# A change to a kernel

A Trainium2 kernel in Tile for eight cores. Each change is traced through the code before it is run; then its result is given, and at the end why.

## The inputs

From the reference program:

~~~python
kernel_name = 'mk_conv_preact_d2_conv_nchw192_122339'
~~~

The reference program's inputs, by name, type and shape, before any split over the cores:

~~~text
x: bfloat16 [2, 192, 64, 64]
L0_conv_w_qkv: bfloat16 [576, 192]
L0_conv_b_qkv: bfloat16 [576]
L0_conv_w_dw: bfloat16 [576, 1, 3, 3]
L0_conv_b_dw: bfloat16 [576]
L0_conv_w_proj: bfloat16 [192, 192]
L0_conv_b_proj: bfloat16 [192]
L0_conv_temperature: bfloat16 [4, 1, 1]
L1_conv_ln_w: bfloat16 [192]
L1_conv_ln_b: bfloat16 [192]
L1_conv_Wq: bfloat16 [192, 192]
L1_conv_Wk: bfloat16 [192, 192]
L1_conv_Wv: bfloat16 [192, 192]
L1_conv_w1: bfloat16 [1]
L1_conv_w2: bfloat16 [1]
~~~

## The kernel

This version passes the check below. Parts that the changes do not touch are left out, as marked.

~~~python
import numpy as np
import ml_dtypes
import concourse.bass as bass
import concourse.tile as tile
from concourse import mybir
F32 = mybir.dt.float32
BF = mybir.dt.bfloat16
AF = mybir.ActivationFunctionType
ALU = mybir.AluOpType
PSUM = bass.MemoryType.PSUM
ET = mybir.EngineType
C = 192
HD = 48
N = 4096
HC = 96
QC = 1024
EPS = 1e-5
def input_shard_spec():
    return {
        "x": ("core_a", None, None, None),
        "L0_conv_temperature": (("core_b", "hbm"), None, None),
    }
# ... lines 23 to 43 left out
def kernel(tc, ins, outs):
    nc = tc.nc
    V, A, T, G, S = nc.vector, nc.scalar, nc.tensor, nc.gpsimd, nc.sync
# ... lines 47 to 56 left out
    with (
        tc.tile_pool(name="ld", bufs=1) as ld,
# ... lines 59 to 61 left out
    ):
        xs = ld.tile([HC, 2, N], BF, name="xs")
# ... lines 64 to 67 left out
        cb = ld.tile([128, 644], BF, name="cb")
        A.dma_start(out=cb[:], in_=cb_d[:])
# ... lines 70 to 72 left out
        DUP = cb[0:48, 194:322]
        wq_sb = ld.tile([HD, 3, C], BF, name="wq_sb")
        for t in range(3):
            A.dma_start(out=wq_sb[:, t, :], in_=inp["L0_conv_w_qkv"][bass.ds(hidx * HD + t * C, HD), :])
        G6 = ld.tile([HC, 4, 96], F32, name="G6")
        A.dma_start(out=G6[:].rearrange("p k c -> p (k c)"), in_=cf_d[:, 0:384])
        prm = ld.tile([HD, 27], BF, name="prm")
# ... lines 80 to 82 left out
        b24 = ld.tile([24, 128], BF, name="b24")
        G.memset(b24[:], 0.0)
        G.dma_start(out=b24[0:12, 0:48], in_=inp["L0_conv_b_qkv"].rearrange("(r p) -> r p", p=48))
        G.dma_start(out=b24[12:24, 0:48], in_=inp["L0_conv_b_dw"].rearrange("(r p) -> r p", p=48))
        tempb = ld.tile([128, 1], BF, name="tempb")
        A.dma_start(out=tempb[:], in_=inp["L0_conv_temperature"].rearrange("a b c -> (a b c)").partition_broadcast(128))
        wp_sb = ld.tile([HC, 2, C], BF, name="wp_sb")
        S.dma_start(out=wp_sb[:], in_=inp["L0_conv_w_proj"].rearrange("(a p) c -> p a c", a=2))
        bp_sb = ld.tile([HC, 2], BF, name="bp_sb")
        S.dma_start(out=bp_sb[:], in_=inp["L0_conv_b_proj"].rearrange("(a p) -> p a", a=2))
        bdv_sb = ld.tile([HD, 4], BF, name="bdv_sb")
        S.dma_start(out=bdv_sb[:], in_=inp["L0_conv_b_dw"][2 * C:3 * C].rearrange("(h p) -> p h", h=4))
        w1_sb = ld.tile([HC, 3, 2, C], BF, name="w1_sb")
        for i, nme in enumerate(("Wq", "Wk", "Wv")):
            S.dma_start(out=w1_sb[:, i], in_=inp["L1_conv_" + nme].rearrange("(a p) c -> p a c", a=2))
        lnb_row = ld.tile([HC, 2, C], BF, name="lnb_row")
        S.dma_start(out=lnb_row[:, 0, :], in_=inp["L1_conv_ln_w"].partition_broadcast(HC))
        S.dma_start(out=lnb_row[:, 1, :], in_=inp["L1_conv_ln_b"].partition_broadcast(HC))
        lnb_col = ld.tile([HC, 2], BF, name="lnb_col")
        S.dma_start(out=lnb_col[:], in_=inp["L1_conv_ln_b"].rearrange("(a p) -> p a", a=2))
        w12 = ld.tile([128, 2], BF, name="w12")
        S.dma_start(out=w12[:, 0:1], in_=inp["L1_conv_w1"].partition_broadcast(128))
        S.dma_start(out=w12[:, 1:2], in_=inp["L1_conv_w2"].partition_broadcast(128))
        bad = ld.tile([128, 1], F32, name="bad")
        flag = ld.tile([1, 1], mybir.dt.int32, name="flag")
        def run(slow):
            sbc = tc.tile_pool(name="sbs" if slow else "sb", bufs=1)
            sb = sbc.__enter__()
            psc = tc.tile_pool(name="ps", bufs=1, space=PSUM)
            ps = psc.__enter__()
            def mt(name):
                return ps.tile([128, 512], F32, tag="m", name=name, bufs=2)
            def at_(name):
                return ps.tile([128, 512], F32, tag="acc", name=name, bufs=2)
            def st(name):
                return ps.tile([128, 2, 512], F32, tag="S", name=name, bufs=2)
            def mm(out, lhsT, rhs, start=True, stop=True, **kw):
                T.matmul(out, lhsT, rhs, start=start, stop=stop, **kw)
            l0c = tc.tile_pool(name="l0", bufs=1)
            l0 = l0c.__enter__()
            l0rc = tc.tile_pool(name="l0r", bufs=2)
            l0r = l0rc.__enter__()
            qkp = l0.tile([128, 66, 66], BF, name="qkp")
            vC = l0.tile([112, 66, 64], BF, name="vC")
            vA = l0.tile([112, 66, 64], BF, name="vA")
            vsb = l0.tile([128, 32, 64], BF, name="vsb")
            qd = l0.tile([128, 4, 2, 512], BF, name="qd")
            kh = l0.tile([128, 4, 512], BF, name="kh")
            if slow:
                G.memset(bad[:], 0.0)
            warm = sb.tile([128, 512], BF, name="warm")
            V.memset(warm[:], 0.0)
            WTr = sb.tile([HC, 2, 256], BF, name="WTr")
            V.memset(WTr[:], 0.0)
            dgv = sb.tile([112, 6, HD], BF, name="dgv")
# ... lines 138 to 148 left out
            G.memset(vA[64:112, :, 63:64], 0.0)
            def warmup(k, name):
                p = st(name)
                for i in range(k):
                    mm(p[:, i % 2, :], warm[:, 0:128], warm[:])
            st0 = sb.tile([HC, 12, 6], F32, name="st0")
            sA = sb.tile([HC, 2, 2], F32, name="sA")
            junk = l0.tile([HC, 1024], BF, name="junk")
            D2 = cb[:, 418:420]
            cmask = sb.tile([128, 1], F32, name="cmask")
            G.tensor_copy(cmask[:], cb[:, 546:547])
            def bnA(q):
                V.bn_stats(st0[:, q, :], xs[:, 0, q * 512:(q + 1) * 512])
            def actA(q):
                sl = slice(q * 1024, (q + 1) * 1024)
                A.activation(junk[:], xs[:, 1, sl], AF.Identity, accum_out=sA[:, 0, q - 2:q - 1])
                A.activation(junk[:], xs[:, 1, sl], AF.Square, accum_out=sA[:, 1, q - 2:q - 1])
# ... lines 166 to 185 left out
            prmd = sb.tile([128, 33], F32, name="prmd")
# ... lines 187 to 191 left out
            dg = sb.tile([128, 9, 64], BF, name="dg")
# ... lines 193 to 200 left out
            absT = sb.tile([128, 1], F32, name="absT")
            tempf = sb.tile([128, 1], F32, name="tempf")
            V.tensor_copy(tempf[:], tempb[:])
            V.scalar_tensor_tensor(absT[:], tempf[:], -1.0, tempf[:], ALU.mult, ALU.max)
            biasq = sb.tile([128, 1], F32, name="biasq")
            biask = sb.tile([128, 1], F32, name="biask")
# ... lines 207 to 215 left out
            def group_fin(p, name):
                g = sb.tile([HC, 2, 2], F32, name=name + "_g")
                V.tensor_copy(g[:].rearrange("p a s -> p (a s)"), p[0:96, 0:4])
                var = sb.tile([HC, 2], F32, name=name + "_v")
                V.tensor_tensor(var[:], g[:, :, 0], g[:, :, 0], ALU.mult)
                V.tensor_tensor(var[:], g[:, :, 1], var[:], ALU.subtract)
                V.tensor_scalar(var[:], var[:], 0.0, EPS, ALU.max, ALU.add)
                A.activation(var[:], var[:], AF.Ln)
                r = sb.tile([HC, 2], F32, name=name + "_r")
                A.activation(r[:], var[:], AF.Exp, scale=-0.5)
                return g[:, :, 0], r
            mv = sb.tile([HC, 2, 2], F32, name="mv")
            mq = sb.tile([HC, 2], F32, name="mq")
            V.bn_aggr(mv[:, 1, :], st0[:, 8:12, :].rearrange("p q s -> p (q s)"))
            V.bn_aggr(mv[:, 0, :], st0[:, 0:8, :].rearrange("p q s -> p (q s)"))
            V.tensor_tensor(mq[:], mv[:, :, 0], mv[:, :, 0], ALU.mult)
            V.tensor_tensor(mv[:, :, 1], mq[:], mv[:, :, 1], ALU.add)
            pg = mt("pg0")
            for q in range(2):
                mm(pg[0:96, 2:4], G6[:, 2, :], sA[:, :, q], start=(q == 0), stop=False)
            mm(pg[0:96, 2:4], G6[:, 1, :], mv[:, 1, :], start=False, stop=True)
            mm(pg[0:96, 0:2], G6[:, 0, :], mv[:, 0, :])
            m0, r0 = group_fin(pg, "g0")
            warmup(8, "w2")
            WTs = sb.tile([HC, 2, 256], BF, name="WTs")
            V.tensor_scalar(WTs[:, 0, :], WTr[:, 0, :], r0[:, 0:1], None, ALU.mult)
            A.activation(WTs[:, 1, :], WTr[:, 1, :], AF.Identity, scale=r0[:, 1:2])
            mhl = sb.tile([HC, 2, 2], BF, name="mhl")
            V.tensor_copy(mhl[:, :, 0], m0)
            V.tensor_tensor(mhl[:, :, 1], m0, mhl[:, :, 0], ALU.subtract)
            pb = mt("pb")
            for a in range(2):
                mm(pb[:, 0:2], WTs[:, a, 0:128], mhl[:, a, :], start=(a == 0), stop=(a == 1))
            biasqk = sb.tile([128, 1], F32, name="biasqk")
            V.tensor_tensor(biasqk[0:64], prmd[0:64, 27:28], pb[0:64, 0:1], ALU.subtract)
            V.tensor_tensor(biasqk[64:128], prmd[64:128, 28:29], pb[64:128, 0:1], ALU.subtract)
            V.tensor_tensor(biasqk[:], biasqk[:], pb[:, 1:2], ALU.subtract)
            pbv = mt("pbv")
            for a in range(2):
                mm(pbv[:, 0:2], WTs[:, a, 128:256], mhl[:, a, :], start=(a == 0), stop=(a == 1))
            biasv = sb.tile([128, 1], F32, name="biasv")
            V.tensor_tensor(biasv[:], prmd[:, 29:30], pbv[:, 0:1], ALU.subtract)
            V.tensor_tensor(biasv[:], biasv[:], pbv[:, 1:2], ALU.subtract)
            def pre_qk(c, p=None, act=False):
                p = mt(f"pqk{c}")[:] if p is None else p
                for a in range(2):
                    mm(p, WTs[:, a, 0:128], xs[:, a, c * 512:(c + 1) * 512], start=(a == 0), stop=(a == 1))
                o, i_ = qkp[:, 1 + 8 * c:9 + 8 * c, 1:65], p.rearrange("p (r w) -> p r w", r=8)
                if act:
                    A.activation(o, i_, AF.Identity, bias=biasqk[:])
                else:
                    V.tensor_scalar(o, i_, biasqk[:], None, ALU.add)
            def pre_v(c, p=None):
                p = mt(f"pv{c}")[:] if p is None else p
                for a in range(2):
                    mm(p, WTs[:, a, 128:256], xs[:, a, c * 512:(c + 1) * 512], start=(a == 0), stop=(a == 1))
                r0_, r1_ = 1 + 8 * c, 9 + 8 * c
                if c < 3:
                    A.activation(vC[0:64, r0_:r1_, :], p[0:64, :].rearrange("p (r w) -> p r w", r=8), AF.Identity, bias=biasv[0:64])
                else:
                    V.tensor_scalar(vC[0:64, r0_:r1_, :], p[0:64, :].rearrange("p (r w) -> p r w", r=8), biasv[0:64], None, ALU.add)
                G.tensor_copy(vC[64:112, r0_ - 1:r1_ - 1, :], vC[0:48, r0_:r1_, :])
                G.tensor_copy(vA[0:64, r0_:r1_, 1:64], vC[0:64, r0_:r1_, 0:63])
                G.tensor_copy(vA[64:112, r0_:r1_, 0:63], vC[0:48, r0_:r1_, 1:64])
            dws = {}
            def dw_taps(i, ks, mk=mt):
                if 0 in ks:
                    dws[i] = (mk(f"dq{i}"), mk(f"dk{i}"))
                pq, pk = dws[i]
                for k in ks:
                    dy, dx = k // 3, k % 3
                    for c in range(2):
                        r = (2 * i + c) * 8 + dy
                        for (pp_, p0) in ((pq, 0), (pk, 64)):
                            mm(pp_[64 * c:64 * c + 64, :], dg[p0:p0 + 64, k, :], qkp[p0:p0 + 64, r:r + 8, dx:dx + 64],
                               start=(k == 0), stop=(k == 8))
            def dw_ev(i):
                pq, pk = dws.pop(i)
                qr = l0r.tile([128, 512], BF, name="qr")
                kr = l0r.tile([128, 512], BF, name="kr")
                if i == 0:
                    A.activation(kr[:], pk[:], AF.Identity, bias=biask[:])
                V.tensor_scalar(qr[:], pq[:], biasq[:], None, ALU.add)
                if i > 0:
                    V.tensor_scalar(kr[:], pk[:], biask[:], None, ALU.add)
                sq = l0r.tile([128, 2, 512], BF, name="sq")
                V.tensor_tensor(sq[:, 0, :], qr[:], qr[:], ALU.mult)
                if i == 0:
                    A.activation(sq[:, 1, :], kr[:], AF.Square)
                else:
                    V.tensor_tensor(sq[:, 1, :], kr[:], kr[:], ALU.mult)
                dws[i] = (qr, kr, sq)
            def dw_norm(i):
                qr, kr, sq = dws[i]
                pn = mt(f"pn{i}")
                for w in range(2):
                    for t in range(4):
                        o = w * 8 + t * 2
                        mm(pn[:, o:o + 2], sq[0:112, w, t * 128:(t + 1) * 128], M2)
                rn = l0r.tile([128, 16], F32, name="rn")
                V.tensor_scalar(rn[:], pn[:, 0:16], 1e-24, None, ALU.max)
                dws[i] = (qr, kr, rn)
            def dw_rn(i):
                qr, kr, rn = dws[i]
                A.activation(rn[:], rn[:], AF.Ln, scale=float(2 ** 24))
                A.activation(rn[:], rn[:], AF.Exp, scale=-0.5)
                V.tensor_scalar(rn[:, 0:8], rn[:, 0:8], float(2 ** 12), None, ALU.mult)
                V.tensor_scalar(rn[:, 8:16], rn[:, 8:16], float(2 ** 12), tempf[:], ALU.mult, ALU.mult)
                R = l0r.tile([128, 16, 64], BF, name="R")
                V.tensor_copy(R[:, 8:16], rn[:, 8:16].unsqueeze(2).to_broadcast([128, 8, 64]))
                V.memset(R[:, 8:16, 48:49], 1.0)
                e_ = V if i == 0 else G
                e_.tensor_copy(R[:, 0:8], rn[:, 0:8].unsqueeze(2).to_broadcast([128, 8, 64]))
                e_.memset(R[:, 0:8, 48:49], 1.0)
                dws[i] = (qr, kr, R)
            def dw_scale(i, ws=(1, 0)):
                qr, kr, R = dws[i]
                for w in ws:
                    raw = (qr, kr)[w]
                    pbc = mt(f"pbc{i}_{w}")
                    for t in range(4):
                        o = w * 8 + t * 2
                        mm(pbc[:, t * 128:(t + 1) * 128], R[:, o:o + 2, :].rearrange("p a b -> p (a b)"), I128)
                    if w == 0:
                        V.tensor_tensor(qd[:, i, 0, :], raw[:], pbc[:], ALU.mult)
                        V.tensor_copy(qd[0:64, i, 1, :], qd[64:128, i, 0, :])
                        (A.copy if i == 0 else V.tensor_copy)(qd[64:128, i, 1, :], qd[0:64, i, 0, :])
                    else:
                        V.tensor_tensor(kh[:, i, :], raw[:], pbc[:], ALU.mult)
            def dw_v(i, half):
                if half == 0:
                    dws["v", i] = mt(f"dv{i}")
                pv = dws["v", i]
                for t in range(4 * half, 4 * half + 4):
                    r = (8 * i + t) * 2
                    for k, (src, dr) in enumerate(((vC, 0), (vC, 2), (vA, 0), (vA, 1), (vA, 2))):
                        mm(pv[:, t * 48:(t + 1) * 48], src[:, r + dr:r + dr + 2, :], dgv[:, k, :], start=(k == 0), stop=(k == 4))
                if half == 1:
                    dws.pop(("v", i))
                    V.tensor_copy(vsb[:, 8 * i:8 * i + 8, 0:48], pv[:, 0:384].rearrange("p (t c) -> p t c", t=8))
            acc_of, s_of, e_of = {}, {}, {}
            def avlag(n):
                vi = SEQ[n][0]
                m = n - VFIRST[vi]
                if vi == 0:
                    return 2
                return {0: 4, 1: 4, 2: 4, 3: 3, 4: 3, 5: 3}.get(m, 2)
            def emitS(n):
                vi, g, i, t, par = SEQ[n]
                s = st(f"s{n}")
                s_of[n] = s
                for c in range(2):
                    for r in range(2):
                        mm(s[64 * c:64 * c + 64, r, :],
                           kh[64 * r:64 * r + 64, i, t * 128 + 64 * c:t * 128 + 64 * c + 64],
                           qd[64 * r:64 * r + 64, g, par, :])
            def emitE(n):
                s = s_of.pop(n)
                e = l0r.tile([128, 1024], BF, name="e", bufs=7)
                e_of[n] = e
                sf = s[:].rearrange("p a b -> p (a b)")
                A.activation(e[:], sf, AF.Exp)
            def emitAV(n):
                vi, g, i, t, par = SEQ[n]
                first, last = n == VFIRST[vi], n == VLAST[vi]
                if first:
                    acc_of[vi] = (at_(f"acc{vi}a"), at_(f"acc{vi}b"))
                acc = acc_of[vi]
                e = e_of.pop(n)
                for b in range(2):
                    kt = 8 * i + 4 * b + t
# ... lines 387 to 390 left out
            WpT = sb.tile([128, 4, C], BF, name="WpT")
            G.memset(WpT[:], 0.0)
            bpp = sb.tile([HC, 2], F32, name="bpp")
            Xcm = sb.tile([97, 2, N], BF, name="Xcm")
            S.dma_start(out=Xcm[96:97, 0, :], in_=one_d[:])
            xsq = sb.tile([HC, 2, N], BF, name="xsq")
            Xtm = sb.tile([128, 32, 194], BF, name="Xtm")
            G.memset(Xtm[:, :, 96:97], 1.0)
            G.memset(Xtm[:, :, 193:194], 1.0)
            gram = sb.tile([HC, 2, 97], F32, name="gram")
            def prep_proj(a):
                for hh in range(2):
                    p = mt(f"wpt{a}{hh}")
                    for h2 in range(2):
                        h = hh * 2 + h2
                        for r in (0, 64):
                            mm(p[r:r + 48, h2 * 96:h2 * 96 + 96], wp_sb[:, a, h * 48:(h + 1) * 48], I128[0:96, 0:96])
                    for r in (0, 64):
                        V.tensor_copy(WpT[r:r + 48, 2 * hh:2 * hh + 2, a * HC:(a + 1) * HC], p[r:r + 48, 0:192].rearrange("p (h c) -> p h c", h=2))
            def prep_projb():
                p = mt("pbp")
                for a in range(2):
                    for h in range(4):
                        mm(p[0:96, a:a + 1], WpT[0:48, h, a * HC:(a + 1) * HC], bdv_sb[:, h:h + 1], start=(h == 0), stop=(h == 3))
                V.tensor_tensor(bpp[:], p[0:96, 0:2], bp_sb[:], ALU.add)
            fin = {}
            s2g = [l0.tile([128, 512], F32, name=f"s2_{g}") for g in range(4)]
            s2b = [l0.tile([128, 512], BF, name=f"s2b_{g}") for g in range(4)]
            seen = set()
            def fin_acc(vi):
                g = VIS[vi][0]
                acc = acc_of.pop(vi)
                dst = s2b[g] if vi == LASTV[g] else s2g[g]
                if g in seen:
                    V.tensor_tensor(s2g[g][:], s2g[g][:], acc[0][:], ALU.add)
                    V.tensor_tensor(dst[:], s2g[g][:], acc[1][:], ALU.add)
                elif vi == 8:
                    for hh in range(2):
                        sl = slice(256 * hh, 256 * hh + 256)
                        A.copy(s2g[g][:, sl], acc[0][:, sl])
                        V.tensor_tensor(dst[:, sl], s2g[g][:, sl], acc[1][:, sl], ALU.add)
                else:
                    V.tensor_copy(s2g[g][:], acc[0][:])
                    V.tensor_tensor(dst[:], s2g[g][:], acc[1][:], ALU.add)
                seen.add(g)
            def fin_den(g):
                pd = mt(f"pd{g}")
                for t in range(4):
                    mm(pd[:, 2 * t:2 * t + 2], s2b[g][:, t * 128:(t + 1) * 128], D2)
                Rd = l0r.tile([128, 8], BF, name="rd")
                V.reciprocal(Rd[:], pd[:, 0:8])
                fin[g] = Rd
            def fin_send(g):
# ... lines 444 to 448 left out
                at = l0r.tile([128, 512], BF, name="at")
                V.tensor_tensor(at[:], s2[:], pr_[:], ALU.mult)
                ag = l0r.tile([128, 8, 512], BF, name="ag")
# ... lines 452 to 456 left out
            def fin_my(g):
                ag = fin[g]
                my = l0r.tile([128, 4, 512], BF, name="my")
                if g < 3:
                    G.tensor_copy(my[:], ag[:, bass.ds(bidx * 4, 4), :])
                else:
                    V.tensor_copy(my[:, 0:1], ag[:, bass.ds(bidx * 4, 1), :])
                    A.copy(my[:, 3:4], ag[:, bass.ds(bidx * 4 + 3, 1), :])
                    V.tensor_copy(my[:, 1:3], ag[:, bass.ds(bidx * 4 + 1, 2), :])
                fin[g] = my
            stL = sb.tile([HC, 2, 6], F32, name="stL")
            sL = sb.tile([HC, 2, 2], F32, name="sL")
# ... lines 469 to 521 left out
            e1p = sb.tile([HC, 2, 2], F32, name="e1p")
            def gram_sums(src, dst):
                gtmp = sb.tile([HC, 2, 96], F32, name="gtmp" + ("p" if dst is e1p else "s"))
                V.tensor_tensor(gtmp[:], src[:, :, 0:96], I128[0:96, 0:96].unsqueeze(1).to_broadcast([96, 2, 96]), ALU.mult)
                V.tensor_copy(dst[:, :, 0:1], src[:, :, 96:97])
                V.reduce_sum(dst[:, :, 1], gtmp[:], axis=mybir.AxisListType.X)
            def stat_prev():
                gram_sums(gram[:], e1p)
            Wc = sb.tile([HC, 3, 2, C], BF, name="Wc")
            M1T = sb.tile([HC, 2, 2, 97], BF, name="M1T")
            M1Z = sb.tile([HC, 2, C], BF, name="M1Z")
            WvT = sb.tile([HC, 2, C], BF, name="WvT")
            qb = sb.tile([HC, 2, 2], F32, name="qb")
            qbb = sb.tile([HC, 2, 2], BF, name="qbb")
            czq = sb.tile([97, 2], F32, name="czq")
            czb = sb.tile([HC, 2], BF, name="czb")
            WvTh = sb.tile([97, 2, C], BF, name="WvTh")
            ab = sb.tile([128, 2], F32, name="ab")
            tmpw = sb.tile([HC, 2, C], F32, name="tmpw")
            e12 = sb.tile([128, 2], F32, name="e12")
            mx = sb.tile([128, 1], F32, name="mx")
            def prep_ab(k):
                if k == 0:
                    V.tensor_tensor(mx[:], w12[:, 0:1], w12[:, 1:2], ALU.max)
                    V.tensor_scalar(e12[:], w12[:], mx[:], None, ALU.subtract)
                elif k == 1:
                    A.activation(e12[:], e12[:], AF.Exp)
                else:
                    V.tensor_tensor(mx[:], e12[:, 0:1], e12[:, 1:2], ALU.add)
                    V.reciprocal(mx[:], mx[:])
                    V.tensor_scalar(ab[:], e12[:], mx[:], None, ALU.mult)
            sm = sb.tile([HC, 2], F32, name="sm")
            def prep_w(i):
                G.tensor_tensor(tmpw[:], w1_sb[:, i], lnb_row[:, 0:1, :].to_broadcast([HC, 2, C]), ALU.mult)
                V.reduce_sum(sm[:], tmpw[:], axis=mybir.AxisListType.X)
                V.tensor_scalar(sm[:], sm[:], 1.0 / C, None, ALU.mult)
                G.tensor_tensor(Wc[:, i], tmpw[:], sm[:].unsqueeze(2).to_broadcast([HC, 2, C]), ALU.subtract)
            def prep_q(i):
                G.tensor_tensor(tmpw[:], w1_sb[:, i], lnb_row[:, 1:2, :].to_broadcast([HC, 2, C]), ALU.mult)
                V.reduce_sum(qb[:, i, :], tmpw[:], axis=mybir.AxisListType.X)
                V.tensor_copy(qbb[:, i, :], qb[:, i, :])
            def prep_m(dst):
                l, r_ = (0, 1) if dst == "T" else (1, 0)
                p = mt("pm" + dst)
                for cc_ in range(2):
                    for d in range(2):
                        mm(p[0:96, cc_ * 192:(cc_ + 1) * 192], Wc[:, l, d, cc_ * HC:(cc_ + 1) * HC], Wc[:, r_, d, :], start=(d == 0), stop=(d == 1))
                if dst == "T":
                    V.tensor_copy(M1T[:].rearrange("p a b c -> p (a b) c")[:, :, 0:96], p[0:96, 0:384].rearrange("p (k c) -> p k c", k=4))
                else:
                    V.tensor_copy(M1Z[:].rearrange("p a c -> p (a c)"), p[0:96, 0:384])
            def prep_s():
# ... lines 574 to 582 left out
                V.tensor_copy(czb[:], p[0:96, 2:4])
                p = mt("pkc")
                for d in range(2):
                    mm(p[96:97, 0:1], qbb[:, 0, d:d + 1], qbb[:, 1, d:d + 1], start=(d == 0), stop=(d == 1), tile_position=(0, 96))
                V.tensor_copy(czq[96:97, 1:2], p[96:97, 0:1])
            wvT = sb.tile([HC, 2, C], BF, name="wvT")
            def prep_v(k):
                if k < 2:
                    p = mt(f"pwvT{k}")
                    for cc_ in range(2):
                        for d in range(2):
                            w_ = Wc[:, 2, d, cc_ * HC:(cc_ + 1) * HC] if k == 0 else w1_sb[:, 2, d, cc_ * HC:(cc_ + 1) * HC]
                            mm(p[0:96, cc_ * 192 + d * 96:cc_ * 192 + (d + 1) * 96], w_, I128[0:96, 0:96])
                    V.tensor_copy((WvT, wvT)[k][:].rearrange("p a c -> p (a c)"), p[0:96, 0:384])
                    return
                p = mt("pvb")
                for cc_ in range(2):
                    mm(p[96:97, 0:192], lnb_col[:, cc_:cc_ + 1], wvT[:, cc_, :], start=(cc_ == 0), stop=(cc_ == 1), tile_position=(0, 96))
                V.tensor_copy(WvTh[96:97, 1, :], p[96:97, 0:192])
            def true_max0(g):
                mx = l0r.tile([128, 2, 512], BF, name="mx0")
                first = [True, True]
                for i in range(4):
                    for t in range(4):
                        for par in range(2):
                            s = st("smx")
                            for c in range(2):
                                for r in range(2):
                                    mm(s[64 * c:64 * c + 64, r, :], kh[64 * r:64 * r + 48, i, t * 128 + 64 * c:t * 128 + 64 * c + 64],
                                       qd[64 * r:64 * r + 48, g, par, :])
                            for r in range(2):
                                b = r ^ par
                                if first[b]:
                                    V.tensor_copy(mx[:, b, :], s[:, r, :])
                                else:
                                    V.tensor_tensor(mx[:, b, :], mx[:, b, :], s[:, r, :], ALU.max)
                                first[b] = False
                mc = l0r.tile([128, 8], BF, name="mc0")
                for b in range(2):
                    p = mt("pmx")
                    for t in range(4):
                        mm(p[:, t * 128:(t + 1) * 128], mx[:, b, t * 128:(t + 1) * 128], I128)
                    V.reduce_max(mc[:, 4 * b:4 * b + 4], p[:].rearrange("p (t k) -> p t k", t=4), axis=mybir.AxisListType.X)
                p = mt("pmr")
                mm(p[0:8, 0:128], mc[:], I128)
                mr = l0r.tile([8, 128], BF, name="mr0")
                V.tensor_copy(mr[:], p[0:8, 0:128])
                for r in range(2):
                    for par in range(2):
                        b = r ^ par
                        S.dma_start(out=qd[48 + 64 * r:49 + 64 * r, g, par, :].rearrange("o (j t) -> o j t", j=4), in_=mr[4 * b:4 * b + 4, :])
            pre_qk(0)
            pre_qk(1, act=True)
            pre_qk(2, at_("pqa2")[:])
            pv01 = st("pv01")
            for c in range(2):
                pre_v(c, pv01[:, c, :])
            dw_taps(0, range(9))
            dw_ev(0)
            pv2 = st("pv2")
            pre_v(2, pv2[:, 0, :])
            dw_norm(0)
            dw_rn(0)
            pre_qk(3, pv2[:, 1, :], act=True)
            pre_qk(4, at_("pqa4")[:], act=True)
            dw_v(0, 0)
            dw_scale(0)
            dw_v(0, 1)
            dw_taps(1, range(4), at_)
            VIS = [(0, (0, 1)), (1, (0, 1)), (0, (2,)), (1, (2,)), (0, (3,)), (2, (0, 1)), (1, (3,)), (2, (2, 3)), (3, (0, 1, 2, 3))]
            LASTV = {g: vi for vi, (g, _) in enumerate(VIS)}
            SEQ, VFIRST, VLAST = [], {}, {}
            for vi, (g, bl) in enumerate(VIS):
                VFIRST[vi] = len(SEQ)
                for i in bl:
                    for t in range(4):
                        for par in range(2):
                            SEQ.append((vi, g, i, t, par))
                VLAST[vi] = len(SEQ) - 1
            bg = {}
            def at_step(n, *fs):
                bg.setdefault(n, []).extend(fs)
            conv = {}
            def at_conv(n, *fs):
                conv.setdefault(n, []).extend(fs)
            at_conv(0, lambda: dw_taps(1, range(4, 7)))
            at_conv(1, lambda: dw_taps(1, range(7, 9)), lambda: dw_ev(1))
            at_conv(4, lambda: dw_norm(1))
            at_conv(5, lambda: dw_rn(1), lambda: pre_v(3))
            at_conv(6, lambda: dw_scale(1, (1,)))
            at_conv(7, lambda: pre_v(4))
            at_conv(10, lambda: dw_scale(1, (0,)))
            at_conv(8, lambda: dw_v(1, 0))
            at_conv(9, lambda: dw_v(1, 1))
            for (b, i) in ((10, 2), (27, 3)):
                at_conv(b + 0, lambda i=i: pre_qk(2 * i + 1))
                at_conv(b + 1, lambda i=i: pre_v(2 * i + 1))
                if i < 3:
                    at_conv(b + 2, lambda i=i: pre_qk(2 * i + 2))
                    at_conv(b + 3, lambda i=i: pre_v(2 * i + 2))
                o = b + 4
                for q in range(5):
                    at_conv(o + q, lambda i=i, q=q: dw_taps(i, range(2 * q, min(9, 2 * q + 2))))
                at_conv(o + 4, lambda i=i: dw_ev(i))
                at_conv(o + 7, lambda i=i: dw_norm(i))
                at_conv(o + 8, lambda i=i: dw_v(i, 0))
                at_conv(o + 9, lambda i=i: dw_rn(i))
                at_conv(o + 10, lambda i=i: dw_v(i, 1))
                at_conv(o + 12, lambda i=i: dw_scale(i, (1,)))
                at_conv(o + 13, lambda i=i: dw_scale(i, (0,)))
            at_step(45, lambda: prep_proj(0))
            at_step(47, lambda: prep_proj(1))
# ... lines 695 to 697 left out
            FS = {0: (60, 62, 69, (74, 75, 77, 78), (79, 80, 83, 84), (86, 87)),
                  1: (85, 87, 92, (93, 94, 99, 100), (105, 106, 107, 108), (109, 110)),
# ... lines 700 to 727 left out
            NS = 128
            emitS(0)
            emitS(1)
            avq = []
            for n in range(NS):
                emitE(n)
                while avq and n >= avq[0] + avlag(avq[0]):
                    emitAV(avq.pop(0))
                avq.append(n)
                for f in bg.pop(n, ()):
                    f()
                if n + 2 < NS:
                    emitS(n + 2)
            assert not bg, bg
            while avq:
                emitAV(avq.pop(0))
            fin_acc(8)
            warmup(6, "wa")
            fin_den(3)
            fin_send(3)
            warmup(16, "wb")
            fin_my(3)
            fin_proj(3, 0)
            fin_proj(3, 1)
            mvL = sb.tile([HC, 2, 2], F32, name="mvL")
            mqL = sb.tile([HC, 2], F32, name="mqL")
            for a in range(2):
                V.bn_aggr(mvL[:, a, :], stL[:, a, :])
            V.tensor_tensor(mqL[:], mvL[:, :, 0], mvL[:, :, 0], ALU.mult)
            V.tensor_tensor(mvL[:, :, 1], mqL[:], mvL[:, :, 1], ALU.add)
            pgL = mt("pgL")
            mm(pgL[0:96, 0:4], G6[:, 2, :], e1p[:].rearrange("p a s -> p (a s)"), start=True, stop=False)
            mm(pgL[0:96, 0:4], G6[:, 3, :], mvL[:].rearrange("p a s -> p (a s)"), start=False, stop=False)
# ... lines 761 to 767 left out
            l1c = tc.tile_pool(name="l1", bufs=1, reuse_waits="tile")
            l1 = l1c.__enter__()
            l1rc = tc.tile_pool(name="l1r", bufs=2, reuse_waits="tile")
            l1r = l1rc.__enter__()
            psc = tc.tile_pool(name="ps1", bufs=1, space=PSUM, reuse_waits="tile")
            ps1 = psc.__enter__()
            def tt_(name):
                return ps1.tile([128, 512], F32, tag="t", name=name, bufs=4)
            def ut_(name):
                return ps1.tile([128, 512], F32, tag="u", name=name, bufs=4)
            rm = sb.tile([HC, 2], F32, name="rm")
            V.tensor_tensor(rm[:], r1[:], m1, ALU.mult)
            Xg = l1.tile([HC, 2, QC], BF, name="Xg")
            def make_xg(n):
                for a in range(2):
                    V.tensor_scalar(Xg[:, a, n * 512:(n + 1) * 512], Xcm[0:96, a, bass.ds(hidx * QC + n * 512, 512)],
                                    r1[:, a:a + 1], rm[:, a:a + 1], ALU.mult, ALU.subtract)
            wst = sb.tile([HC, 2, 2], BF, name="wst")
            wsq = sb.tile([HC, 2, 2], BF, name="wsq")
            r2 = sb.tile([HC, 3, 2], F32, name="r2")
            cst = sb.tile([HC, 2, 2], F32, name="cst")
            rmh = sb.tile([HC, 2, 2], BF, name="rmh")
            onesf = sb.tile([HC, 128], F32, name="onesf")
# ... lines 791 to 805 left out
            cbc = sb.tile([128, 2], F32, name="cbc")
            A.copy(cbc[:], pc[:, 0:2])
            def tok_mm(p, k, sl):
                for a in range(2):
                    mm(p[:, 2 * k:2 * k + 2], Xcm[0:96, a, sl], wst[:, a, :], start=(a == 0), stop=False)
                for a in range(2):
                    mm(p[:, 2 * k:2 * k + 2], xsq[:, a, sl], wsq[:, a, :], start=False, stop=(a == 1))
            def tok_var(p, k, name):
                mu = sb.tile([128, k], F32, name=name + "_mu")
                e2 = sb.tile([128, k], F32, name=name + "_e2")
                pv_ = p[:, 0:2 * k].rearrange("p (j s) -> p j s", s=2)
                V.tensor_scalar(mu[:], pv_[:, :, 0], cbc[:, 0:1], None, ALU.add)
                V.tensor_scalar(e2[:], pv_[:, :, 1], cbc[:, 1:2], None, ALU.add)
                V.tensor_tensor(mu[:], mu[:], mu[:], ALU.mult)
                V.tensor_tensor(e2[:], e2[:], mu[:], ALU.subtract)
                V.tensor_scalar(e2[:], e2[:], 0.0, EPS, ALU.max, ALU.add)
                A.activation(e2[:], e2[:], AF.Ln)
                return e2
            Qa = l1.tile([97, 2, QC], BF, name="Qa")
            zst = {}
            def own_stats(n):
                p = tt_(f"pown{n}")
                for t in range(4):
                    tok_mm(p, t, bass.ds(hidx * QC + n * 512 + t * 128, 128))
                lnq = tok_var(p, 4, f"own{n}")
                Rq = l1r.tile([128, 4], BF, name="Rq")
                A.activation(Rq[:], lnq[:], AF.Exp, scale=-0.5)
                zst[n] = Rq
            def zmm(n, jc):
                p = ut_(f"pq{n}{jc}") if n == 0 else tt_(f"pq{n}{jc}")
                for a in range(2):
                    mm(p[0:97, :], M1T[:, a, jc, :], Xg[:, a, n * 512:(n + 1) * 512], start=(a == 0), stop=(a == 1))
                return p
            def rbc_of(n):
                Rq = zst.pop(n)
                p = tt_(f"pbq{n}")
                for t in range(4):
                    mm(p[0:97, t * 128:(t + 1) * 128], Rq[:, t:t + 1].to_broadcast([128, 97]), I128)
                rbc = l1r.tile([97, 512], F32, name="rbc")
                A.copy(rbc[:], p[0:97, :])
                return rbc
            def qa_fin(n, jc, p, rbc):
                qt_ = l1r.tile([97, 512], F32, name="qt_")
                V.tensor_tensor(qt_[:], p[0:97, :], rbc[:], ALU.mult)
                if jc == 1:
                    A.activation(Qa[:, jc, n * 512:(n + 1) * 512], qt_[:], AF.Identity, scale=rcol[:, jc:jc + 1], bias=czr[:, jc:jc + 1])
                else:
                    V.tensor_scalar(Qa[:, jc, n * 512:(n + 1) * 512], qt_[:], rcol[:, jc:jc + 1], czr[:, jc:jc + 1], ALU.mult, ALU.add)
            rstd = sb.tile([128, 32], F32, name="rstd")
            rstd15 = sb.tile([128, 32], F32, name="rstd15")
            nlr = sb.tile([128, 32], F32, name="nlr")
            stdb = sb.tile([128, 32], BF, name="stdb")
            def key_mm(j0, j1):
                p = tt_(f"ptk{j0}")
                for j in range(j0, j1):
                    tok_mm(p, j - j0, slice(j * 128, (j + 1) * 128))
                return p
            def key_stats(p, j0, j1):
                lv = tok_var(p, j1 - j0, f"key{j0}")
                A.activation(stdb[:, j0:j1], lv[:], AF.Exp, scale=0.5)
                A.activation(rstd[:, j0:j1], lv[:], AF.Exp, scale=-0.5)
                A.activation(rstd15[:, j0:j1], lv[:], AF.Exp, scale=-0.75)
                V.tensor_scalar(nlr[:, j0:j1], lv[:], -0.5, None, ALU.mult)
                V.tensor_copy(Xtm[:, j0:j1, 193], stdb[:, j0:j1])
            def warm1(k, name):
                p = ut_(name)
                for i in range(k):
                    mm(p[:], warm[:, 0:128], warm[:])
# ... lines 874 to 889 left out
            rcol = sb.tile([97, 2], F32, name="rcol")
            G.memset(rcol[:], 1.0)
            G.tensor_copy(rcol[0:96, :], r1[:])
            czr = sb.tile([97, 2], F32, name="czr")
# ... lines 894 to 907 left out
            def late_k():
                pk1 = key_mm(8, 32)
                key_stats(pk1, 8, 32)
                pt = tt_("pstd")
                mm(pt[0:24, 0:128], stdb[:, 8:32], I128)
                stdT = sb.tile([24, 128], BF, name="stdT")
                V.tensor_copy(stdT[:], pt[0:24, 0:128])
                S.dma_start(out=Xcm[96:97, 1, 1024:4096].rearrange("o (j t) -> o j t", j=24), in_=stdT[:])
            r1p = sb.tile([HC, 2], F32, name="r1p")
            base = l1.tile([HC, 2, QC], F32, name="base")
            def late_a():
                make_xg(1)
                own_stats(1)
            def late_b():
                rbc = rbc_of(1)
                for jc in range(2):
                    qa_fin(1, jc, zmm(1, jc), rbc)
            def late_c():
                for a in range(2):
                    V.tensor_scalar(WvTh[0:96, a, :], WvT[:, a, :], r1[:, a:a + 1], None, ALU.mult)
                pr = tt_("pr")
                k = 0
                for a in range(2):
                    for hl in range(2):
                        mm(pr[96:97, 0:192], rmh[:, a, hl:hl + 1], WvT[:, a, :], start=(k == 0), stop=(k == 3), tile_position=(0, 96))
                        k += 1
                V.tensor_copy(WvTh[96:97, 0, :], pr[96:97, 0:192])
            def late_d():
                V.tensor_scalar(r1p[:], r1[:], 1.0, None, ALU.add)
                for a in range(2):
                    V.tensor_scalar(base[:, a, :], Xcm[0:96, a, bass.ds(hidx * QC, QC)], r1p[:, a:a + 1], rm[:, a:a + 1], ALU.mult, ALU.subtract)
            s1, e1, racc = {}, {}, {}
            CH = [(0, 512), (512, 256), (768, 256)]
            STEPS = [(n, jj) for n in range(len(CH)) for jj in range(16)]
            mb = []
            def true_max1(n):
                q0, w = CH[n]
                mx = l1r.tile([128, 512], BF, name="mx1")
# ... lines 946 to 953 left out
                m_ = l1.tile([128, w], F32, name=f"mb{n}")
                for t in range(w // 128):
                    p = tt_("pmx1")
                    mm(p[:, 0:128], mx[:, t * 128:(t + 1) * 128], I128)
                    mc = l1r.tile([128, 1], F32, name="mc1")
                    V.reduce_max(mc[:], p[:, 0:128], axis=mybir.AxisListType.X)
                    mcb = l1r.tile([128, 128], BF, name="mcb")
# ... lines 961 to 965 left out
            def S1(k):
                n, jj = STEPS[k]
                q0, w = CH[n]
                s1[k] = []
                for b in range(2):
                    j = jj * 2 + b
                    s = tt_(f"t{n}_{j}")
                    for a in range(2):
                        mm(s[:, 0:w], Xcm[0:97, a, j * 128:(j + 1) * 128], Qa[:, a, q0:q0 + w], start=(a == 0), stop=(a == 1))
                    s1[k].append(s)
            def E1(k):
# ... lines 977 to 979 left out
                e = l1r.tile([128, 2, 512], BF, name="e1", bufs=3)
                rr = l1r.tile([128, 2, 512], BF, name="rr", bufs=3)
                r2t = l1r.tile([128, 2, 512], BF, name="r2t", bufs=3)
                def ex(b):
                    j = jj * 2 + b
                    if slow:
                        sh = l1r.tile([128, 512], F32, name="sh")
                        V.scalar_tensor_tensor(sh[:, 0:w], s[b][:, 0:w], rstd[:, j:j + 1], mb[n][:], ALU.mult, ALU.subtract)
                        A.activation(e[:, b, 0:w], sh[:, 0:w], AF.Exp, bias=nlr[:, j:j + 1])
                        return
                    A.activation(e[:, b, 0:w], s[b][:, 0:w], AF.Exp, bias=nlr[:, j:j + 1], scale=rstd[:, j:j + 1])
                def re(b):
                    j = jj * 2 + b
                    V.tensor_scalar(rr[:, b, 0:w], s[b][:, 0:w], rstd15[:, j:j + 1], 0.0, ALU.mult, ALU.max)
# ... lines 994 to 1014 left out
            def U1(n):
                q0, w = CH[n]
                acc = racc.pop(n)
                U = l1r.tile([128, 4, 194], BF, name="U")
                cn = l1r.tile([128, 4], F32, name="cn")
                dn = l1r.tile([128, 4], F32, name="dn")
                tmp = l1r.tile([128, 4, 194], F32, name="utmp")
# ... lines 1022 to 1026 left out
                lo = l1r.tile([128, 4], F32, name="lo")
                hi = l1r.tile([128, 4], F32, name="hi")
# ... lines 1029 to 1038 left out
            def O1(n):
                q0, w = CH[n]
                last = n == len(CH) - 1
                U = outq.pop(n)
                UT = l1r.tile([97, 2, 512], BF, name="UT")
# ... lines 1044 to 1049 left out
                otf = l1r.tile([HC, 2 * w + ex_], BF, name=f"ot{n}", bufs=1)
                ot = otf[:, 0:2 * w].rearrange("p (a f) -> p a f", a=2)
                if last:
                    badb = l1r.tile([128, 2], BF, name="badb", bufs=1)
# ... lines 1054 to 1062 left out
                og = l1r.tile([HC, 8, 2 * w + ex_], BF, name=f"og{n}", bufs=1)
# ... lines 1064 to 1072 left out
                if last and not slow:
                    fs = sb.tile([1, 1], F32, name="fs")
# ... lines 1075 to 1109 left out
~~~

## The check

Each version is built for the chip and then run in the instruction-level simulator with its race detector on. The run must end, and the outputs must be finite and agree with the reference within bounds. A version can fail by a data race, a semaphore race, a deadlock, NaN or inf, wrong values, a read of memory that it has not written, or a refusal by the build. The simulator fills memory that was never written with NaN and refuses most reads of bytes that still belong to an earlier tile. Tile gives a tile its slot at its first write; tiles of one tag take their slots in the order in which the code first writes them, while other ready work may be reordered; a deadlock over slots is found when the kernel is built.

## Change 1, to the kernel above

~~~diff
--- before.py
+++ after.py
@@ -281,7 +281,7 @@
             def dw_taps(i, ks, mk=mt):
                 if 0 in ks:
                     dws[i] = (mk(f"dq{i}"), mk(f"dk{i}"))
-                pq, pk = dws[i]
+                pq, pk = dws[i][0:2]
                 for k in ks:
                     dy, dx = k // 3, k % 3
                     for c in range(2):
@@ -289,62 +289,61 @@
                         for (pp_, p0) in ((pq, 0), (pk, 64)):
                             mm(pp_[64 * c:64 * c + 64, :], dg[p0:p0 + 64, k, :], qkp[p0:p0 + 64, r:r + 8, dx:dx + 64],
                                start=(k == 0), stop=(k == 8))
-            def dw_ev(i):
-                pq, pk = dws.pop(i)
-                qr = l0r.tile([128, 512], BF, name="qr")
-                kr = l0r.tile([128, 512], BF, name="kr")
-                if i == 0:
-                    A.activation(kr[:], pk[:], AF.Identity, bias=biask[:])
-                V.tensor_scalar(qr[:], pq[:], biasq[:], None, ALU.add)
-                if i > 0:
-                    V.tensor_scalar(kr[:], pk[:], biask[:], None, ALU.add)
-                sq = l0r.tile([128, 2, 512], BF, name="sq")
-                V.tensor_tensor(sq[:, 0, :], qr[:], qr[:], ALU.mult)
-                if i == 0:
-                    A.activation(sq[:, 1, :], kr[:], AF.Square)
-                else:
-                    V.tensor_tensor(sq[:, 1, :], kr[:], kr[:], ALU.mult)
-                dws[i] = (qr, kr, sq)
-            def dw_norm(i):
-                qr, kr, sq = dws[i]
+            def dw_ev(i, ws=(0, 1)):
+                if len(dws[i]) == 2:
+                    qk = l0r.tile([128, 2, 512], BF, name="qk")
+                    sq = l0r.tile([128, 2, 512], BF, name="sq")
+                    rn = l0r.tile([128, 16], F32, name="rn")
+                    R = l0r.tile([128, 16, 64], BF, name="R")
+                    dws[i] = dws[i] + (qk, sq, rn, R)
+                qk, sq = dws[i][2:4]
+                for w in ws:
+                    on_act = i == 0 and w == 1
+                    if on_act:
+                        A.activation(qk[:, w, :], dws[i][w][:], AF.Identity, bias=(biasq, biask)[w][:])
+                        A.activation(sq[:, w, :], qk[:, w, :], AF.Square)
+                    else:
+                        V.tensor_scalar(qk[:, w, :], dws[i][w][:], (biasq, biask)[w][:], None, ALU.add)
+                        V.tensor_tensor(sq[:, w, :], qk[:, w, :], qk[:, w, :], ALU.mult)
+            def dw_norm(i, ws=(0, 1)):
+                sq, rn = dws[i][3:5]
                 pn = mt(f"pn{i}")
-                for w in range(2):
+                for w in ws:
                     for t in range(4):
                         o = w * 8 + t * 2
                         mm(pn[:, o:o + 2], sq[0:112, w, t * 128:(t + 1) * 128], M2)
-                rn = l0r.tile([128, 16], F32, name="rn")
-                V.tensor_scalar(rn[:], pn[:, 0:16], 1e-24, None, ALU.max)
-                dws[i] = (qr, kr, rn)
-            def dw_rn(i):
-                qr, kr, rn = dws[i]
-                A.activation(rn[:], rn[:], AF.Ln, scale=float(2 ** 24))
-                A.activation(rn[:], rn[:], AF.Exp, scale=-0.5)
-                V.tensor_scalar(rn[:, 0:8], rn[:, 0:8], float(2 ** 12), None, ALU.mult)
-                V.tensor_scalar(rn[:, 8:16], rn[:, 8:16], float(2 ** 12), tempf[:], ALU.mult, ALU.mult)
-                R = l0r.tile([128, 16, 64], BF, name="R")
-                V.tensor_copy(R[:, 8:16], rn[:, 8:16].unsqueeze(2).to_broadcast([128, 8, 64]))
-                V.memset(R[:, 8:16, 48:49], 1.0)
-                e_ = V if i == 0 else G
-                e_.tensor_copy(R[:, 0:8], rn[:, 0:8].unsqueeze(2).to_broadcast([128, 8, 64]))
-                e_.memset(R[:, 0:8, 48:49], 1.0)
-                dws[i] = (qr, kr, R)
+                o, e_ = 8 * ws[0], 8 * ws[-1] + 8
+                V.tensor_scalar(rn[:, o:e_], pn[:, o:e_], 1e-24, None, ALU.max)
+            def dw_rn(i, ws=(0, 1)):
+                rn, R = dws[i][4:6]
+                o, e_ = 8 * ws[0], 8 * ws[-1] + 8
+                A.activation(rn[:, o:e_], rn[:, o:e_], AF.Ln, scale=float(2 ** 24))
+                A.activation(rn[:, o:e_], rn[:, o:e_], AF.Exp, scale=-0.5)
+                for w in reversed(ws):
+                    o = 8 * w
+                    if w == 0:
+                        V.tensor_scalar(rn[:, o:o + 8], rn[:, o:o + 8], float(2 ** 12), None, ALU.mult)
+                    else:
+                        V.tensor_scalar(rn[:, o:o + 8], rn[:, o:o + 8], float(2 ** 12), tempf[:], ALU.mult, ALU.mult)
+                    e_ = V if i == 0 or w == 1 else G
+                    e_.tensor_copy(R[:, o:o + 8], rn[:, o:o + 8].unsqueeze(2).to_broadcast([128, 8, 64]))
+                    e_.memset(R[:, o:o + 8, 48:49], 1.0)
             def dw_scale(i, ws=(1, 0)):
-                qr, kr, R = dws[i]
+                qk, R = dws[i][2], dws[i][5]
                 for w in ws:
-                    raw = (qr, kr)[w]
                     pbc = mt(f"pbc{i}_{w}")
                     for t in range(4):
                         o = w * 8 + t * 2
                         mm(pbc[:, t * 128:(t + 1) * 128], R[:, o:o + 2, :].rearrange("p a b -> p (a b)"), I128)
                     if w == 0:
-                        V.tensor_tensor(qd[:, i, 0, :], raw[:], pbc[:], ALU.mult)
+                        V.tensor_tensor(qd[:, i, 0, :], qk[:, 0, :], pbc[:], ALU.mult)
                         V.tensor_copy(qd[0:64, i, 1, :], qd[64:128, i, 0, :])
                         (A.copy if i == 0 else V.tensor_copy)(qd[64:128, i, 1, :], qd[0:64, i, 0, :])
                     else:
-                        V.tensor_tensor(kh[:, i, :], raw[:], pbc[:], ALU.mult)
+                        V.tensor_tensor(kh[:, i, :], qk[:, 1, :], pbc[:], ALU.mult)
             def dw_v(i, half):
                 if half == 0:
-                    dws["v", i] = mt(f"dv{i}")
+                    dws["v", i] = (at_ if i == 0 else mt)(f"dv{i}")
                 pv = dws["v", i]
                 for t in range(4 * half, 4 * half + 4):
                     r = (8 * i + t) * 2
@@ -641,14 +640,14 @@
             dw_ev(0)
             pv2 = st("pv2")
             pre_v(2, pv2[:, 0, :])
+            warmup(3, "w3")
             dw_norm(0)
             dw_rn(0)
+            dw_v(0, 0)
             pre_qk(3, pv2[:, 1, :], act=True)
             pre_qk(4, at_("pqa4")[:], act=True)
-            dw_v(0, 0)
+            warmup(2, "w4")
             dw_scale(0)
-            dw_v(0, 1)
-            dw_taps(1, range(4), at_)
             VIS = [(0, (0, 1)), (1, (0, 1)), (0, (2,)), (1, (2,)), (0, (3,)), (2, (0, 1)), (1, (3,)), (2, (2, 3)), (3, (0, 1, 2, 3))]
             LASTV = {g: vi for vi, (g, _) in enumerate(VIS)}
             SEQ, VFIRST, VLAST = [], {}, {}
@@ -665,16 +664,19 @@
             conv = {}
             def at_conv(n, *fs):
                 conv.setdefault(n, []).extend(fs)
-            at_conv(0, lambda: dw_taps(1, range(4, 7)))
-            at_conv(1, lambda: dw_taps(1, range(7, 9)), lambda: dw_ev(1))
-            at_conv(4, lambda: dw_norm(1))
-            at_conv(5, lambda: dw_rn(1), lambda: pre_v(3))
+            at_conv(0, lambda: dw_taps(1, range(4)))
+            at_conv(1, lambda: dw_taps(1, range(4, 7)))
+            at_conv(2, lambda: dw_taps(1, range(7, 9)), lambda: dw_ev(1, (1,)))
+            at_conv(4, lambda: dw_norm(1, (1,)))
+            at_conv(5, lambda: dw_rn(1, (1,)), lambda: dw_ev(1, (0,)))
             at_conv(6, lambda: dw_scale(1, (1,)))
-            at_conv(7, lambda: pre_v(4))
-            at_conv(10, lambda: dw_scale(1, (0,)))
+            at_conv(7, lambda: pre_v(3), lambda: dw_norm(1, (0,)))
+            at_conv(8, lambda: dw_rn(1, (0,)))
+            at_conv(9, lambda: pre_v(4))
+            at_conv(11, lambda: dw_scale(1, (0,)))
             at_conv(8, lambda: dw_v(1, 0))
-            at_conv(9, lambda: dw_v(1, 1))
-            for (b, i) in ((10, 2), (27, 3)):
+            at_conv(10, lambda: dw_v(1, 1))
+            for (b, i) in ((11, 2), (27, 3)):
                 at_conv(b + 0, lambda i=i: pre_qk(2 * i + 1))
                 at_conv(b + 1, lambda i=i: pre_v(2 * i + 1))
                 if i < 3:
@@ -696,7 +698,7 @@
             for vi in range(8):
                 at_step(VLAST[vi] + 2, lambda vi=vi: fin_acc(vi))
             FS = {0: (60, 62, 69, (74, 75, 77, 78), (79, 80, 83, 84), (86, 87)),
-                  1: (85, 87, 92, (93, 94, 99, 100), (105, 106, 107, 108), (109, 110)),
+                  1: (84, 86, 92, (94, 95, 99, 100), (105, 106, 107, 108), (109, 110)),
                   2: (101, 103, 110, (112, 113, 115, 116), (118, 119, 120, 121), (122, 123))}
             for g in range(3):
                 sd, ss, sm_, sp, sx, sg = FS[g]
@@ -727,6 +729,7 @@
                 bg[n] = conv[n] + bg.get(n, [])
             NS = 128
             emitS(0)
+            dw_v(0, 1)
             emitS(1)
             avq = []
             for n in range(NS):
~~~

### Trace

1. Hunks in order.
- `dw_taps`: `dws[i][0:2]` instead of a two-way unpack. Touches PSUM tiles `dq`/`dk`.
- `dw_ev`, `dw_norm`, `dw_rn` take `ws`. `qr`/`kr` become `qk` [128,2,512]; `sq`, `rn`, `R` are created with it in `l0r`.
- `dw_scale`: reads `qk` and `R` out of the tuple. `dw_v`: `i == 0` takes tag "acc" instead of "m".
- Prologue: `warmup(3, "w3")` and `warmup(2, "w4")` added (tag "S"); `dw_v(0, 0)` moved earlier; `dw_v(0, 1)` and `dw_taps(1, range(4), at_)` removed there.
- `at_conv` table: chunk 1 rescheduled on steps 0 to 11; `dw_v(1, 1)` from 9 to 10; chunk 2 base from 10 to 11.
- `FS[1]`: 85, 87 become 84, 86, and two send/proj steps become 94, 95.
- `dw_v(0, 1)` placed between `emitS(0)` and `emitS(1)`.

2. Tuple bookkeeping. After `dw_taps`, `dws[i]` has two entries; the first `dw_ev` makes six: dq, dk, qk, sq, rn, R. `dw_ev` uses `[2:4]` = qk, sq; `dw_norm` uses `[3:5]` = sq, rn; `dw_rn` uses `[4:6]` = rn, R; `dw_scale` uses 2 and 5. For chunk 1 the second call, `dw_ev(1, (0,))`, finds length six and creates nothing. The indices agree.

3. Is every part of the split tiles written before it is read? For `ws=(1,)`: `sq[:, 1]` at step 2; `rn[:, 8:16]` at 4; `R[:, 8:16]` at 5, all 64 columns through the broadcast copy and then column 48; `dw_scale(1, (1,))` at 6 reads `R` from o = 8 to 15. For `ws=(0,)`: 5, 7, 8 and 11 give the same chain on 0:8. The Ln/Exp slices are `o:e_`, so 8:16 and 0:8. Closed. The operands are PSUM to SBUF on Vector or Scalar, and Gpsimd sees only `rn` and `R` in SBUF, which is legal under its lack of a PSUM port.

4. Can tag "m" (two slots) lock? At step 0 `dq1` and `dk1` take both. `dk1` is last read by `dw_ev(1, (1,))` at step 2, and `dq1` by `dw_ev(1, (0,))` at 5. `pn1` at 4 needs one slot. The read of `dk1` does not depend on `pn1`, so that slot comes free. Then `pbc1_1` at 6, `pv3` and a second `pn1` at 7, `dv1` at 8 to 10, `pv4` at 9: at most `dv1` plus one short tile. No cycle appears.

5. Tag "acc": `pqa2`, `dv0`, `pqa4` in that order of first write. `pqa4` takes the slot of `pqa2` once evacuated; `dv0` ends with the copy to `vsb` in `dw_v(0, 1)`. `acc0a` and `acc0b` come at `emitAV(0)`, later. Tag "S": `pv01`, `pv2`, `w3`, `w4`, `s0`. `w3` takes the slot of `pv01` while `pv2` is still open; `pre_qk(3, pv2[:, 1, :])` needs nothing of `w4`. It closes without a cycle.

6. Are the convolution rows in place? `dw_taps(1, ...)` reads `qkp` rows 16 to 33; `pre_qk(3)` writes 25 to 32 and `pre_qk(4)` 33 to 40, both before the loop. `dw_v(1, 0)` at 8 reads `vC` rows 16 to 25; `pre_v(3)` at 7 writes 25 to 32 and lower rows 24 to 31. `dw_v(1, 1)` at 10 reads up to row 33; `pre_v(4)` at 9 writes 33 to 40. That explains the move to 10. Inputs hold.

7. Consumers of chunk 1. `SEQ` for vi = 0 is g = 0, blocks (0, 1): n = 0..7 have i = 0 and n = 8..15 have i = 1. `emitS(8)` is traced at the end of n = 6, after `bg[6]` with `dw_scale(1, (1,))`: `kh[:, 1]` is ready. `emitS(16)`, the first to use `qd[:, 1]`, is traced at n = 14, after `dw_scale(1, (0,))` at 11. Both close.

8. Is `vsb[:, 8:16, 0:48]` ready for `emitAV(8)`? Its printed writer is `V.tensor_copy(vsb[:, 8 * i:8 * i + 8, 0:48], ...)` under `if half == 1`, in `dw_v(1, 1)`, for all eight tiles at once. The loop body order is `emitE(n)`, then `while avq and n >= avq[0] + avlag(avq[0]): emitAV(...)`, then `for f in bg.pop(n, ()): f()`. `avlag` returns 2 for vi = 0.
- n = 0, 1: nothing popped. n = 2: `emitAV(0)`, with `vsb` 0..7 written by the moved `dw_v(0, 1)` before the loop.
- n = 9: `emitAV(7)`, i = 0. Then `bg[9]` is now only `pre_v(4)`.
- n = 10: avq = [8, 9], and 10 >= 8 + 2, so `emitAV(8)` is traced. It has i = 1, t = 0, so `kt = 8 * i + 4 * b + t` gives 8 and 12. Only afterwards does `bg[10]` run `dw_v(1, 1)`.
- n = 11: `emitAV(9)`, after the copy.

Before the change `dw_v(1, 1)` was in step 9, one iteration ahead. Now the value tiles 8 and 12 are used by n = 8 ahead of their only printed writer.

9. Could scheduling repair this? Dependencies follow the traced access history. A read traced before a write becomes a write-after-read, so the copy must wait for the matmuls of `emitAV(8)`. No reorder can put the copy first. The matmul lines of `emitAV` and the initial fills near `vsb` are left out; `kt` spans 0..31, exactly the tile axis of `vsb`. A fill limited to the columns beyond 0:48 leaves never-written bytes; a full constant fill would make it stale data instead.

10. Remaining places. Chunk 2 with base 11: `dw_v(2, 1)` at 25, `dw_scale(2, (1,))` at 27; vi = 2 starts at n = 32 with `emitS(32)` at 30, so it is in time. Chunk 3 is unchanged: its scale of k at 43 against `emitS(48)` at 46. `FS[1]`: vi = 6 covers n = 72..79, `fin_acc(6)` is at 81, and 84 follows it. The step lists past that are partly left out.

11. Weighing. The tuple, slots, rows and `kh`/`qd` timings hold. The fault is certain in trace order: `emitAV(8)` at n = 10 precedes `dw_v(1, 1)` of the same step, so `vsb` tiles 8 and 12 are read before any printed write of columns 0:48. The forecast is a read of never-written memory; NaN on the way is the same fault seen later, and wrong values is the outcome only if a hidden line fills all of `vsb`.

Verdict before the run: it reads memory that it has not written, or goes out of bounds (chance of passing: 5 in 100).

### Result

The version read memory that it had not written, or went out of bounds.

~~~text
concourse.bass_interp.WorkerFailure: Worker process crashed during simulation: 1 (exit code 1), 2 (exit code 1), 3 (exit code 1), 4 (exit code 1), 5 (exit code 1), 6 (exit code 1), 7 (exit code 1), 8 (exit code 1)
Worker 1 raised RuntimeError: Attempt to read data for sbuf tensor vsb_165 (id: 25) accessed memory that's partially uninitialized
(The other workers' errors are in this exception's `raised`, and on stderr.)
~~~

## Trying a fix

Steps 8 and 9 found it: the message's vsb_165 is `vsb`, and the read is that of `emitAV(8)` in iteration 10, traced before `dw_v(1, 1)`. The copy must be traced in iteration 9, behind the `pre_v(4)` that supplies its rows 32 and 33.

~~~diff
--- before.py
+++ after.py
@@ -676,5 +676,5 @@
             at_conv(11, lambda: dw_scale(1, (0,)))
             at_conv(8, lambda: dw_v(1, 0))
-            at_conv(10, lambda: dw_v(1, 1))
+            at_conv(9, lambda: dw_v(1, 1))
             for (b, i) in ((11, 2), (27, 3)):
                 at_conv(b + 0, lambda i=i: pre_qk(2 * i + 1))
~~~

Step 9's list becomes `pre_v(4)` then `dw_v(1, 1)`, since `at_conv` appends in the order of its calls. Rows 32 and 33 are thus written before the taps, and `vsb` tiles 8 to 15 before `emitAV(8)`. In tag "m" `dv1` and `pv4` fit its two slots, and `dv1` is released sooner. Later value blocks are written well ahead of use. The remaining risk is a second fault hidden behind the early stop, in the split statistics or the left-out `FS` wiring; it weighs little. Chance of passing: 89 in 100.

The patched version passed the check.

The pass confirms that moving `dw_v(1, 1)` suffices, in the simulator and not on a chip. It cures the fault; the change gives up only that one-step delay. "must be traced in iteration 9" is too strong: an earlier iteration would do, with its `vC` and `vA` rows written first. That `emitAV(8)` makes the read rests on left-out matmul lines. The other hunks were run only together.

## Why change 1 failed

Tile takes dependencies from the traced order, so a write traced after a read of the same bytes waits for that read and cannot supply it. Before the change, `dw_v(1, 1)` stood in the step list one iteration ahead of its first consumer, and that protected `vsb`. No chip run is shown, but the fault is not the simulator's alone: on hardware the matmuls would take whatever SBUF held there.

The trace in hindsight. Step 8 decided it, and its recount of the lag and of the queue holds. Step 9 left open whether a hidden fill covers `vsb`; the message settles that at least part of the bytes read was unwritten. Steps 8 and 9 rested on the left-out matmul lines of `emitAV`. Steps 4 and 5, on slots, are supported by the pass of the patched version. Steps 6, 7 and 10 recount correctly: rows 16 to 33, `emitS(8)` in step 6, `emitS(16)` in step 14, `dw_v(2, 1)` at 25. Step 6's remark that the rows explain the move to 10 gives only a motive: `pre_v(4)` is listed first in step 9, so `dw_v(1, 1)` could have stayed there, as the patched version shows.

To carry over. When a producer is moved in a software-pipelined schedule, compute the consumer's step from its lag and keep the producer's write ahead of that read in the traced order. Within a shared step, check which of the two the loop body emits first.
